# A change to a kernel

A Trainium2 kernel in raw Bass. Each change is traced through the code before it is run; then its result is given, and at the end why.

## The inputs

The reference program's inputs, by name, type and shape:

~~~text
x: float32 [8, 256, 256]
ctx_1024: float32 [8, 77, 256]
L0_attn_mem: float32 [64, 256]
L0_attn_wq: float32 [256, 256]
L0_attn_wk: float32 [256, 256]
L0_attn_wv: float32 [256, 256]
L0_attn_wo: float32 [256, 256]
L0_attn_w1: float32 [1024, 256]
L0_attn_b1: float32 [1024]
L0_attn_w2: float32 [256, 1024]
L0_attn_b2: float32 [256]
L0_attn_lin1: float32 [256, 256]
L0_attn_lin2: float32 [256, 256]
L0_attn_alpha: float32 []
L0_attn_theta: float32 []
L0_xattn_Wq: float32 [256, 256]
L0_xattn_bq: float32 [256]
L0_xattn_Wk: float32 [256, 256]
L0_xattn_bk: float32 [256]
L0_xattn_Wv: float32 [256, 256]
L0_xattn_bv: float32 [256]
L0_xattn_Wo: float32 [256, 256]
L0_xattn_bo: float32 [256]
L0_ffn_router_w: float32 [256, 8]
L0_ffn_router_b: float32 [8]
L0_ffn_routed_w1: float32 [8, 256, 128]
L0_ffn_routed_w3: float32 [8, 256, 128]
L0_ffn_routed_w2: float32 [8, 128, 256]
L0_ffn_shared_w1: float32 [2, 256, 128]
L0_ffn_shared_w3: float32 [2, 256, 128]
L0_ffn_shared_w2: float32 [2, 128, 256]
L1_attn_q_proj: float32 [16, 256, 16]
L1_attn_k_proj: float32 [16, 256, 16]
L1_attn_v_proj: float32 [16, 256, 16]
L1_attn_q_bias: float32 [16, 1, 16]
L1_attn_k_bias: float32 [16, 1, 16]
L1_attn_v_bias: float32 [16, 1, 16]
L1_attn_ln1_g: float32 [256]
L1_attn_ln1_b: float32 [256]
L1_attn_ln2_g: float32 [256]
L1_attn_ln2_b: float32 [256]
L1_attn_ff1_w: float32 [256, 512]
L1_attn_ff1_b: float32 [512]
L1_attn_ff2_w: float32 [512, 256]
L1_attn_ff2_b: float32 [256]
L1_xattn_Wq1: float32 [16, 256, 16]
L1_xattn_bq1: float32 [16, 16]
L1_xattn_Wk1: float32 [16, 256, 16]
L1_xattn_bk1: float32 [16, 16]
L1_xattn_Wv1: float32 [16, 256, 16]
L1_xattn_bv1: float32 [16, 16]
L1_xattn_Wo1: float32 [256, 256]
L1_xattn_bo1: float32 [256]
L1_xattn_Wq2: float32 [16, 256, 16]
L1_xattn_bq2: float32 [16, 16]
L1_xattn_Wk2: float32 [16, 256, 16]
L1_xattn_bk2: float32 [16, 16]
L1_xattn_Wv2: float32 [16, 256, 16]
L1_xattn_bv2: float32 [16, 16]
L1_xattn_Wo2: float32 [256, 256]
L1_xattn_bo2: float32 [256]
L1_ffn_kernel: bfloat16 [256, 256]
L1_ffn_input_scale: float32 [1]
L1_ffn_kernel_scale: float32 [1]
L1_ffn_bias: bfloat16 [256]
L2_attn_w_qkv: float32 [192, 256]
L2_attn_w_out: float32 [256, 64]
L2_xattn_Wq: float32 [256, 256]
L2_xattn_bq: float32 [256]
L2_xattn_Wk: float32 [256, 256]
L2_xattn_bk: float32 [256]
L2_xattn_Wv: float32 [256, 256]
L2_xattn_bv: float32 [256]
L2_xattn_Wo: float32 [256, 256]
L2_xattn_bo: float32 [256]
L2_ffn_gamma_x: float32 [256]
L2_ffn_gamma_slot: float32 [256]
L2_ffn_slot_embeds: float32 [8, 128, 256]
L2_ffn_w1: float32 [256, 1024]
L2_ffn_w2: float32 [1024, 256]
L3_attn_Wa: float32 [256, 256]
L3_attn_ba: float32 [256]
L3_attn_Wb: float32 [256, 256]
L3_attn_bb: float32 [256]
L3_attn_Wc: float32 [256, 256]
L3_attn_bc: float32 [256]
L3_attn_gamma: float32 [256]
L3_attn_beta: float32 [256]
L3_attn_h0: float32 [1, 256]
L3_xattn_fm_w: float32 [16, 16]
L3_xattn_fm_b: float32 [16]
L3_xattn_fc_w: float32 [256, 512]
L3_xattn_fc_b: float32 [256]
L3_ffn_cn_w1: float32 [256, 256]
L3_ffn_cn_b1: float32 [256]
L3_ffn_cn_w2: float32 [256, 128]
L3_ffn_cn_b2: float32 [128]
L3_ffn_cn_w3: float32 [128, 64]
L3_ffn_cn_b3: float32 [64]
L3_ffn_cn_w4: float32 [64, 1]
L3_ffn_cn_b4: float32 [1]
L3_ffn_gc_w1: float32 [256, 128]
L3_ffn_gc_b1: float32 [128]
L3_ffn_gc_w2: float32 [128, 64]
L3_ffn_gc_b2: float32 [64]
L3_ffn_gc_w3: float32 [64, 1]
L3_ffn_gc_b3: float32 [1]
L3_ffn_adaptive_range: float32 [1]
~~~

## The kernel

This version passes the check below. Parts that the changes do not touch are left out, as marked.

~~~python
from contextlib import ExitStack
import concourse.bass as bass
from concourse import mybir
F32 = mybir.dt.float32
BF16 = mybir.dt.bfloat16
U32 = mybir.dt.uint32
I32 = mybir.dt.int32
ALU = mybir.AluOpType
ACT = mybir.ActivationFunctionType
AX = mybir.AxisListType.X
P = 128
B, SEQ, D = 8, 256, 256
TILES = B * SEQ // P
SPARE = 4
KC = D // P
# ... lines 16 to 24 left out
SLOTS, E_SLOT_HID = 1024, 1024
TOPK = 32
NH1 = 64
LN_EPS = 1e-5
# ... lines 29 to 68 left out
def Bag(**things):
    return type("Bag", (), things)
def places(fields):
    at, out = 0, {}
# ... lines 73 to 76 left out
COMMON = ("done", "dve_step", "z", "zT_ps", "zT", "qkv_ps", "q", "kv", "s_ps", "s_sb", "prob", "probT_ps", "probT_a",
          "probT_v", "o_ps", "raw", "back_ps", "o", "oT_ps", "oT", "out_ps", "ctx")
class SignalPool:
    def __init__(self, nc, ctx):
        self.nc, self.ctx, self.sems, self.raised, self.own = nc, ctx, {}, {}, {}
# ... lines 82 to 87 stand in the diff
        sems = self.sems.setdefault(name, [])
        while len(sems) < n:
# ... lines 90 to 92 left out
class Signals:
    def __init__(self, pool, stage, trips, lanes, ahead=(), **per):
        self.stage, self.trips, self.lanes, self.per = stage, trips, lanes, per
        at = {n: pool.called(stage, n) for n in per}
        self.sems = {n: pool.lanes(at[n], lanes) for n in per}
        self.before = [(sem, value) for n in ("done", "zT") if n in pool.sems
                       for sem, value in zip(pool.sems[n], pool.raised[n]) if value]
        self.base = {n: list(pool.raised[at[n]]) for n in per}
        for n, k in per.items():
            for lane in range(lanes):
                pool.raised[at[n]][lane] += trips * k + (n in ahead)
        self.ends = [pool.raised["done"][lane] for lane in (0, 1)]
    def up(self, name, lane=0):
        return self.sems[name][lane], 1
    def at(self, name, lane, trip, n):
        k = self.per[name]
        assert n <= k, (self.stage, name, n, k)
        return self.sems[name][lane], trip * k + (self.base[name][lane] + n)
class Chain:
    def __init__(self, eng, sig, lane, trip, name="dve_step"):
        self.eng, self.sig, self.lane, self.trip, self.name, self.n = eng, sig, lane, trip, name, 0
    def link(self, ins):
        self.n += 1
        ins.then_inc(*self.sig.up(self.name, self.lane))
        self.eng.wait_ge(*self.sig.at(self.name, self.lane, self.trip, self.n))
    def close(self):
        assert self.n == self.sig.per[self.name], (self.sig.stage, self.n)
# ... lines 120 to 122 left out
class Carve:
    def __init__(self, tensor, size):
        self.tensor, self.size, self.at = tensor, size, 0
    def take(self, *shape, dt=None):
        n = 1
        for s in shape:
            n *= s
        words = n if dt is None else (n + 1) // 2
        ap = self.tensor[:, self.at:self.at + words]
        self.at += words
        assert self.at <= self.size, (self.at, self.size)
        if dt is not None:
            ap = ap.bitcast(dt)
        if len(shape) == 2:
            ap = ap.rearrange("p (a b) -> p a b", a=shape[0])
        if len(shape) == 3:
            ap = ap.rearrange("p (a b c) -> p a b c", a=shape[0], b=shape[1])
        return ap
def enter(k, eng, sig):
    for sem, value in sig.before:
        eng.wait_ge(sem, value)
    sem, value = k.loaded[sig.stage]
    if value:
        eng.wait_ge(sem, value)
def hold(k, eng, name):
    eng.sem_inc(k.held[name], 1)
# ... lines 149 to 154 left out
def w_of(k, stage, name, rows=None):
    at, n = k.pack[stage][name]
# ... lines 157 to 159 left out
    at, n = k.rows[stage][name]
    return k.rowslot[stage][0:1, at:at + n]
def spread_of(k, stage, name):
    at, n = k.spread[stage][name]
    return k.slot[stage][:, at:at + n]
def col_of(k, name, c=0, parts=P):
    at, _ = k.colpos[name]
    return k.cols[0:parts, at + c:at + c + 1]
# ... lines 168 to 171 left out
    at, n = k.maskpos[name]
    return k.masks[:, at:at + n]
RSQRT_STEPS = 10
RSQRT_GUESS = float(0x5F3759DF)
def rsqrt(k, link, y, v, t):
    dve = k.nc.vector
    link(dve.tensor_scalar(y.bitcast(I32), v.bitcast(I32), -0.5, RSQRT_GUESS, ALU.mult, ALU.add))
    for _ in range(3):
        link(dve.scalar_tensor_tensor(t, y, -0.5, y, ALU.mult, ALU.mult))
        link(dve.tensor_tensor(t, t, v, ALU.mult))
        link(dve.scalar_tensor_tensor(y, t, 1.5, y, ALU.add, ALU.mult))
def layernorm(k, ch, src, dst, st):
    v = k.nc.vector
    for t in (0, 1):
        ins = v.bn_stats(st[:, 6 * t:6 * t + 6], src[:, t, :])
    ch.link(ins)
    hold(k, ch.eng, "vector")
    for t in (0, 1):
        ins = v.bn_aggr(st[:, 12 + 2 * t:14 + 2 * t], st[:, 6 * t:6 * t + 6])
    ch.link(ins)
    ch.link(v.tensor_scalar(st[:, 16:18], st[:, 13:16:2], LN_EPS, None, ALU.add))
    rsqrt(k, ch.link, st[:, 18:20], st[:, 16:18], st[:, 20:22])
    for t in (0, 1):
# ... lines 195 to 205 stand in the diff
    hold(k, dve, "vector")
    for t in (0, 1):
        k.nc.vector.bn_stats(k.stats[:, bass.ds((tile + t) * 6, 6)], k.xs[:, bass.ds(tile + t, 1), :].squeeze(1))
def norms_vector(k, dve, s):
    v = k.nc.vector
    ch = Chain(dve, s.sig, 0, 0)
    hold(k, dve, "vector")
    of = lambda t: k.stats[:, 6 * (SPARE + t):6 * (SPARE + t + 1)]
    for t in range(TILES - s.fresh, TILES):
        ins = v.bn_stats(of(t), k.xs[:, SPARE + t, :])
    if s.fresh:
        ch.link(ins)
    else:
        dve.wait_ge(*s.ready)
    hold(k, dve, "vector")
    for t in range(TILES):
        ins = v.bn_aggr(k.norm[:, t, :], of(t))
# ... lines 223 to 228 stand in the diff
    norm, rstd = k.norm[:, tiles, :], k.rstd[:, tiles]
    for t in (0, 1):
        ins = k.nc.vector.tensor_scalar(dst[:, t, :], x[:, t, :], norm[:, t, 0:1], rstd[:, t:t + 1], ALU.subtract,
                                        ALU.mult)
    return ins
def ln_vector(k, dve, sig, lane, trip, buf):
    dve.wait_ge(*sig.at("done", lane, trip, 0))
    hold(k, dve, "vector")
    ln_apply(k, trip, lane, 2, buf.z).then_inc(*sig.up("z", lane))
def transpose_z_tensor(k, pe, sig, lane, trip, src, out):
    for c in range(KC):
        for t in (0, 1):
            ins = k.nc.tensor.transpose(out[:, (2 * c + t) * P:(2 * c + t + 1) * P], src[:, t, c * P:(c + 1) * P],
                                        k.ident[:, :])
    return ins
# ... lines 244 to 246 left out
        ins = k.nc.tensor.matmul(out, lhsT, rhs, start=start and i == 0, stop=i == n - 1)
    if row is not None:
        ins = k.nc.tensor.matmul(out, k.ones[0:1, 0:out.shape[0]], row, start=False, stop=True)
    return ins
def proj_feature(k, out, w, src, cols, n):
    return products(k, out, [(w[:, c, cols:cols + n], src[:, c, :]) for c in range(KC)])
def proj_token(k, out, src, t, w, row=None, kc=KC):
    return products(k, out, [(src[:, c, t:t + P], w[:, c, :]) for c in range(kc)], row)
def zT_tensor(k, pe, sig, trip, bufs, at=1):
    for lane, buf in enumerate(bufs):
        pe.wait_ge(*sig.at("z", lane, trip, 1))
        transpose_z_tensor(k, pe, sig, lane, trip, buf.z, bank(k, lane, at)).then_inc(*sig.up("zT_ps", lane))
def zT_scalar(k, act, sig, trip, bufs, at=1):
    for lane, buf in enumerate(bufs):
        act.wait_ge(*sig.at("zT_ps", lane, trip, 1))
        k.nc.scalar.activation(buf.zT.rearrange("p c t -> p (c t)"), bank(k, lane, at), ACT.Copy)\
            .then_inc(*sig.up("zT", lane))
def lane_buffers(k, lanes=2):
    c = Carve(k.arena, k.arena_size)
    bufs = []
    for _ in range(lanes):
        bufs.append(Bag(z=c.take(2, D), zT=c.take(KC, SEQ), st=c.take(22)))
    return c, bufs
LO, HI = 0, 4
def narrow(p, causal, w="", wide=False):
    return Bag(p=p, causal=causal, rounds=3 if causal else 2, nk=P if causal else CTX, w=w, wide=wide,
               vw=PAD if wide else VW, scale=1.0 / 16.0 if wide else 0.25)
def step(a, n, at):
    return Bag(a=a, n=n, at=at % 2)
# ... lines 276 to 281 left out
def narrow_buffers(c, st, causal, zs=1):
    keys = 2 * (SEQ if causal else CTX)
    return Bag(stage=st, z=[c.take(2, D) for _ in range(zs)], zT=c.take(KC, SEQ), qT=[c.take(KC, SEQ) for _ in (0, 1)],
               kT=[c.take(KC, keys) for _ in (0, 1)], v=[c.take(1 + causal, H, VW) for _ in (0, 1)],
               m=c.take(2, 4, 4), rest=c.take(2, 4, 4), parts=c.take(2, 4, PAD, dt=BF16), mT=c.take(SEQ, dt=BF16),
               prob=c.take(4, 4 * SEQ), prob1=c.take(4, 512 * causal), raw=c.take(4, SEQ), rec=c.take(2, H),
               o=c.take(2, D))
def keys_of(s, u):
    return s.kT[u.at][:, :, 0:2 * (SEQ if u.a.causal else CTX)]
def after(eng, s, u, name, i=1):
    if u is not None:
        eng.wait_ge(*s.sig.at(u.a.p + name, 0, u.n, i))
# ... lines 294 to 335 left out
def pair_tops_vector(k, dve, s, u, r):
    src = k.ps[:, HI:HI + 4, :]
    if not u.a.causal:
        out, src = s.m[:, r], src[:, :, 0:4 * CTX].rearrange("p i (j f) -> p i j f", j=4)
    elif r == 0:
        out, src = s.m[:, 0], src.rearrange("p i (j f) -> p i j f", j=4)
    else:
        out, src = s.m[:, 1, :, 2 * r - 2:2 * r], src.rearrange("p i (j f) -> p i j f", j=2)
    after(dve, s, u, "s_ps", r + 1)
    k.nc.vector.tensor_reduce(out, src, AX, ALU.max).then_inc(*s.sig.up(u.a.p + "top"))
def split_tops_vector(k, dve, s, u):
    v = k.nc.vector
    part = lambda i: s.parts[:, :, :, i:12:3]
# ... lines 349 to 357 left out
def turn_tops_tensor(k, pe, s, u, b, at=0):
# ... lines 359 to 361 left out
        ins = k.nc.tensor.transpose(out[:, t * P:(t + 1) * P], s.parts[:, t].rearrange("p i r -> p (i r)"),
                                    k.identb[:, :])
    ins.then_inc(*s.sig.up(u.a.p + "mT_ps"))
def turn_tops_scalar(k, act, s, u, b, at=0):
    after(act, s, u, "mT_ps")
    k.nc.scalar.activation(s.mT, k.ps[:, b, at:at + P].bitcast(BF16), ACT.Copy).then_inc(*s.sig.up(u.a.p + "mT"))
# ... lines 368 to 387 left out
    every, later, first, second = slice(0, SEQ), slice(P, SEQ), slice(0, P), slice(P, SEQ)
    if not u.a.causal:
        ins = turned_pair(k, s, u, r, every, slice(0, CTX), 0, True)
# ... lines 391 to 398 left out
        ins = turned_pair(k, s, u, r - 1, every, first, 0, False)
# ... lines 400 to 415 left out
        at = j % 2 * SEQ
# ... lines 417 to 451 left out
def flat(tile):
    return tile.rearrange("p c t -> p (c t)")
# ... lines 454 to 478 left out
        ins = proj_feature(k, k.ps[:, b, c * SEQ:(c + 1) * SEQ], w_of(k, s.stage, "wk" + u.a.w, KC), s.zT, c * P, P)
# ... lines 480 to 487 left out
        ins = proj_token(k, k.ps[:, b, t * D:(t + 1) * D], s.zT, t * P, w_of(k, s.stage, "wv" + u.a.w, KC))
# ... lines 489 to 496 left out
        ins = proj_feature(k, k.ps[:, b, c * SEQ:(c + 1) * SEQ], w_of(k, s.stage, "wq" + u.a.w, KC), src, c * P, P)
# ... lines 498 to 501 left out
        ins = k.nc.scalar.activation(s.qT[u.at][:, c, :], k.ps[:, b, c * SEQ:(c + 1) * SEQ], ACT.Identity,
                                     bias=col_of(k, f"{s.stage}_bq{u.a.w}", c))
    ins.then_inc(*s.sig.up(u.a.p + "q"))
def turned_z_tensor(k, pe, s, u, b):
    after(pe, s, u, "z")
    turn_tensor(k, s.z[u.n % len(s.z)], k.ps[:, b, :]).then_inc(*s.sig.up(u.a.p + "zT_ps"))
def turned_z_scalar(k, act, s, u, b):
    after(act, s, u, "zT_ps")
    k.nc.scalar.activation(flat(s.zT), k.ps[:, b, :], ACT.Copy).then_inc(*s.sig.up(u.a.p + "zT"))
# ... lines 511 to 514 left out
        ins = k.nc.vector.tensor_scalar(s.z[u.n % len(s.z)][:, t % 2, :], k.xs[:, SPARE + t, :], k.norm[:, t, 0:1],
                                        k.rstd[:, t:t + 1], ALU.subtract, ALU.mult)
    ins.then_inc(*s.sig.up(u.a.p + "z"))
def token_out_tensor(k, s, src, w, b, kc=KC):
    for t in (0, 1):
        ins = proj_token(k, k.ps[:, b, t * D:(t + 1) * D], src, t * P, w, None, kc)
    return ins
def batch_stats_vector(k, dve, s, n):
# ... lines 523 to 525 left out
        ins = k.nc.vector.bn_stats(k.stats[:, 6 * (SPARE + t):6 * (SPARE + t + 1)], k.xs[:, SPARE + t, :])
    ins.then_inc(*s.sig.up("stats"))
# ... lines 528 to 544 left out
    at = lambda i: steps[i] if 0 <= i < len(steps) else None
# ... lines 546 to 549 left out
    s.oT, s.norms = c.take(KC, SEQ), norms_plan(k, st)
    a = narrow("", False)
    s.steps = [step(a, n, n) for n in range(B)]
    s.sig = Signals(k.signals, st, B, 1, z=1, zT_ps=1, zT=1, oT_ps=1, oT=1, out_ps=1, biased=1, done=1, stats=1,
                    **narrow_signals(a))
    k.stats_ready[st] = s.sig.at("stats", 0, B - 1, 1)
    return s
def L2_xattn_tensor(k, pe, s):
    enter(k, pe, s.sig)
    first = s.steps[0]
# ... lines 560 to 563 left out
    for p in range(B + 1):
        now, last, older, soon, _ = neighbours(s.steps, p)
        if now:
# ... lines 567 to 572 stand in the diff
            pair_scores_tensor(k, pe, s, now, last, 1)
        if soon:
            after(pe, s, older, "done")
# ... lines 576 to 581 stand in the diff
            turned_scores_tensor(k, pe, s, now, 0)
        if last:
            after(pe, s, last, "o")
            after(pe, s, soon, "kv")
            turn_tensor(k, s.o, k.ps[:, 2, :]).then_inc(*s.sig.up("oT_ps"))
        if soon:
# ... lines 588 to 596 stand in the diff
    enter(k, act, s.sig)
    turned_z_scalar(k, act, s, s.steps[0], 3)
    query_scalar(k, act, s, s.steps[0], 3)
    for p in range(B + 1):
# ... lines 601 to 606 stand in the diff
            turn_tops_scalar(k, act, s, now, 3)
            turned_probs_scalar(k, act, s, now, 0)
        if last:
            after(act, s, last, "oT_ps")
            k.nc.scalar.activation(flat(s.oT), k.ps[:, 2, :], ACT.Copy).then_inc(*s.sig.up("oT"))
        if soon:
# ... lines 613 to 618 stand in the diff
    constants_vector(k, s)
    norms_vector(k, dve, s.norms)
# ... lines 621 to 623 left out
    for p in range(B + 1):
        now, last, _, soon, later = neighbours(s.steps, p)
# ... lines 626 to 630 left out
            context_kv_vector(k, dve, s, soon, 2)
        if last:
# ... lines 633 to 638 stand in the diff
    enter(k, pool, s.sig)
    for n in range(B):
# ... lines 641 to 679 left out
    return Bag(st=c.take(2, 6), mv=c.take(2, 2), var=c.take(2), rstd=c.take(2), t=c.take(2), z=c.take(2, D),
               zb=c.take(KC, SEQ, dt=BF16), u=c.take(KC * SEQ), power=c.take(KC * SEQ), near=c.take(KC * SEQ),
               q=c.take(KC, SEQ, dt=BF16), y=c.take(2, D, dt=BF16), kernel=c.take(KC, D, dt=BF16), scale=c.take(1),
               **{n: c.take(2) for n in ("r", "rh", "rl", "sh", "sl", "e", "part", "r1", "r2")})
def fp8_times(s):
    cross = [u for u in s.steps if not u.a.causal]
    last = len(s.steps)
# ... lines 687 to 705 left out
def fp8_turn_scalar(k, act, s, u):
    experts(act, s, u, "zT_ps")
    k.nc.scalar.activation(flat(s.f.zb), k.ps[:, 3, :], ACT.Copy).then_inc(*s.sig.up("f_zT"))
# ... lines 709 to 714 left out
        ins = proj_token(k, k.ps[:, 2, t * D:(t + 1) * D], s.f.q, t * P, s.f.kernel)
# ... lines 716 to 721 left out
def fp8_done_vector(k, dve, s, u):
    v, f, x = k.nc.vector, s.f, x_at(k, u.n)
    experts(dve, s, u, "out_ps")
    v.tensor_scalar(flat(f.y), k.ps[:, 2, :], f.scale, None, ALU.mult).then_inc(*s.sig.up("f_scaled"))
# ... lines 726 to 737 left out
    st = "L1_xattn"
    c = Carve(k.arena, k.arena_size)
    s = narrow_buffers(c, st, True)
    s.oT, s.hT, s.norms = c.take(KC, SEQ), [c.take(KC, SEQ) for _ in (0, 1)], norms_plan(k, st)
# ... lines 742 to 744 left out
    s.steps = [step(kind, n, p) for p, (kind, n) in enumerate(order)]
    s.sig = Signals(k.signals, st, B, 1, oT_ps=1, oT=1, hT_ps=1, hT=1, c_oT_ps=1, c_oT=1, out_ps=1, biased=1, c_done=1,
                    done=1, stats=1, **narrow_signals(a), **narrow_signals(b), **fp8_signals())
    s.ready = Signals(k.signals, st, 1, 1, f_prep=27, f_kernel=1)
    k.stats_ready["L1_ffn"] = s.sig.at("stats", 0, B - 1, 1)
    return s
def L1_xattn_tensor(k, pe, s):
    enter(k, pe, s.sig)
    first = s.steps[0]
# ... lines 754 to 758 left out
    for p in range(len(s.steps) + 2):
        now, last, older, soon, _ = neighbours(s.steps, p)
# ... lines 761 to 770 left out
        if older and older.a.causal:
            pe.wait_ge(*s.sig.at("hT", 0, older.n, 1))
# ... lines 773 to 794 left out
        elif soon:
# ... lines 796 to 799 left out
            pe.wait_ge(*s.sig.at("hT", 0, soon.n, 1))
# ... lines 801 to 823 left out
def L1_xattn_scalar(k, act, s):
# ... lines 825 to 828 left out
    for p in range(len(s.steps) + 2):
# ... lines 830 to 847 left out
        if last and last.a.causal:
# ... lines 849 to 852 left out
            ins.then_inc(*s.sig.up("hT"))
# ... lines 854 to 857 left out
def L1_xattn_vector(k, dve, s):
# ... lines 859 to 867 left out
    prep = Chain(dve, s.ready, 0, 0, "f_prep")
# ... lines 869 to 959 left out
def left_scalar(k, act, s, u, t):
    after(act, s, u, "s_ps", t + 1)
    k.nc.scalar.activation(s.left[t], k.ps[:, HI:HI + 4, 0:4 * CTX], ACT.Copy).then_inc(*s.sig.up("x_left"))
# ... lines 963 to 1004 left out
def context_kv_scalar(k, act, s, u, b, first):
    after(act, s, u, "kv_ps")
    if first:
        src = cut(k.ps[:, b, 0:2 * P], chunk=KC)
        for c in range(KC):
            for ab in (0, 1):
                ins = k.nc.scalar.activation(s.kT[u.at][:, c, ab * CTX:(ab + 1) * CTX], src[:, c, 0:CTX], ACT.Identity,
                                             scale=col_of(k, "halves", ab), bias=s.kb[:, c, ab:ab + 1])
# ... lines 1013 to 1069 left out
def L0_selected_tensor(k, pe, s):
# ... lines 1071 to 1081 left out
    pe.wait_ge(*k.loaded["L0_ffn"])
# ... lines 1083 to 1141 left out
def expert_gated_scalar(k, act, s, u, j):
# ... lines 1143 to 1147 left out
    else:
        for e in (0, 1):
            ins = k.nc.scalar.activation(f.h3[i][:, e * EH:(e + 1) * EH], h[:, e * EH:(e + 1) * EH], ACT.Copy,
                                         scale=f.gate[:, t, 2 * g + e:2 * g + e + 1])
# ... lines 1152 to 1631 left out
def group_prob_scalar(k, act, s, n, g):
# ... lines 1633 to 1637 left out
    k.nc.scalar.activation(s.prob[at % PROBS], k.ps[:, base:base + 3, :].rearrange("p b f -> p (b f)"), ACT.Exp,
                           scale=NH1 ** -0.5).then_inc(*s.sig.up("prob"))
# ... lines 1640 to 1918 left out
SC = SLOTS // P
SH_HALF = SLOTS // 2
# ... lines 1921 to 2084 left out
def window_oT_scalar(k, act, s, u):
# ... lines 2086 to 2088 left out
    dst = s.oT.rearrange("p c (t q) -> p c t q", t=2)[:, :, 0:tiles, 0:u.rows]
# ... lines 2090 to 2207 left out
def grad_eT_scalar(k, act, s, g):
    late(act, g, "eT_ps")
    k.nc.scalar.activation(s.eT[g.i][:, :, 0:g.rows], cut(k.ps[:, 5 + 2 * g.i, 0:KC * P], c=KC)[:, :, 0:g.rows],
                           ACT.Copy).then_inc(*g.sig.up("eT"))
# ... lines 2212 to 2306 left out
def L0_attn_tensor(k, pe, s):
# ... lines 2308 to 2366 left out
    pe.wait_ge(*s.gg.at("summed", 0, TILES - 1, 1))
# ... lines 2368 to 2370 left out
    k.nc.tensor.matmul(k.ps[:, 1, 0:D], s.ones, s.e_sum, start=True, stop=True).then_inc(*s.update.up("db_ps"))
# ... lines 2372 to 2389 left out
def L0_attn_scalar(k, act, s):
# ... lines 2391 to 2426 left out
    for n in range(B + 1):
        last = n - 1 if n else None
        for i in range(4):
# ... lines 2430 to 2433 left out
            if i == 1:
                act.wait_ge(*s.memory.at("swaT_ps", 0, last, 1))
                k.nc.scalar.activation(flat(s.swaT), k.ps[:, 0, :], ACT.Copy).then_inc(*s.memory.up("swaT"))
            if i == 2:
# ... lines 2438 to 2442 left out
                k.nc.scalar.activation(flat(s.omT), k.ps[:, 0, :], ACT.Copy).then_inc(*s.memory.up("omT"))
# ... lines 2444 to 2465 left out
def L0_attn_vector(k, dve, s, x_loaded, const_loaded, n_const):
# ... lines 2467 to 2488 left out
    dve.wait_ge(*k.loaded["L0_attn"])
# ... lines 2490 to 2551 left out
def L0_attn_gpsimd(k, pool, s):
    pool.wait_ge(*s.setup.at("ready", 0, 0, 1))
    grad_sums_gpsimd(k, pool, s, tile_of(s, None))
    for t in range(TILES):
# ... lines 2556 to 2559 left out
        k.nc.gpsimd.tensor_tensor(s.g1, s.g1, s.swa_all[:, 2 * n:2 * n + 2, :], ALU.mult).then_inc(*s.memory.up("gated"))
        pool.wait_ge(*s.memory.at("gated", 0, n, 1))
        k.nc.gpsimd.tensor_tensor(x, x, s.g1, ALU.add).then_inc(*s.memory.up("merged"))
# ... lines 2563 to 2583 stand in the diff
                  g_z=1, g_zT_ps=1, g_zT=1, g_ab_ps=1, g_a=1, g_b=1, g_c_ps=1, g_c=1, g_o=1, g_out_ps=1,
                  g_step=34, done=1, stats=1)
# ... lines 2586 to 2599 stand in the diff
        n = 8 * half + j
        if n >= 2:
            pe.wait_ge(*s.sig.at("hid", 0, e, n - 1))
        elif n == 0:
            pe.wait_ge(*s.sig.at("slots", 0, e, 1))
# ... lines 2605 to 2609 left out
        proj_feature(k, k.ps[:, 4 + j % 2, :], w1, s.buf.slotsT[:, :, half * 512:(half + 1) * 512], j * P, P)\
# ... lines 2611 to 2624 left out
def combined_tensor(k, pe, s, e):
    for name, n in (("proc", 2), ("combT_a", 1), ("combT_v", 1)):
        pe.wait_ge(*s.sig.at(name, 0, e, n))
    for t in (0, 1):
        ins = products(k, k.ps[:, 6, t * D:(t + 1) * D],
                       [(s.buf.combT[:, n, t * P:(t + 1) * P], s.buf.out[:, n, :]) for n in range(SC)])
    ins.then_inc(*s.sig.up("out_ps"))
def slot_zT_tensor(k, pe, s, f):
    pe.wait_ge(*s.sig.at("z", 0, f, 1))
# ... lines 2634 to 2645 stand in the diff
                                    k.ident[:, :])
    return ins
def logits_turn_tensor(k, pe, s, f):
    pe.wait_ge(*s.sig.at("l", 0, f, 1))
    for t in (0, 1):
        ins = to_token_tensor(k, s.buf.l.rearrange("p (n t) -> p n t", n=SC), t)
    ins.then_inc(*s.sig.up("l_ps"))
def dispatch_turn_tensor(k, pe, s, f):
    pe.wait_ge(*s.sig.at("disp", 0, f, 1))
# ... lines 2655 to 2658 left out
def slots_tensor(k, pe, s, f):
# ... lines 2660 to 2666 left out
    ins.then_inc(*s.sig.up("slots_ps"))
def combine_turn_tensor(k, pe, s, f):
    pe.wait_ge(*s.sig.at("slots", 0, f, 1))
# ... lines 2670 to 2675 left out
def scan_z_tensor(k, pe, s, n):
    pe.wait_ge(*s.sig.at("g_z", 0, n, 1))
    turn_tensor(k, s.g.zn, k.ps[:, 7, :]).then_inc(*s.sig.up("g_zT_ps"))
# ... lines 2679 to 2691 left out
def scan_out_tensor(k, pe, s, n):
# ... lines 2693 to 2695 left out
    for t in (0, 1):
        for c in range(KC):
            ins = k.nc.tensor.transpose(k.ps[:, 4, (2 * t + c) * P:(2 * t + c + 1) * P],
# ... lines 2699 to 2725 stand in the diff
        if e is not None:
            processed_tensor(k, pe, s, e, 0, 0, 2)
# ... lines 2728 to 2750 left out
def gelu_scalar(k, act, s, e, half, first, last):
    for j in range(first, last):
# ... lines 2753 to 2755 left out
        k.nc.scalar.activation(s.buf.hT[:, j, :], k.ps[:, 4 + j % 2, :], ACT.Gelu).then_inc(*s.sig.up("hid"))
# ... lines 2757 to 2774 left out
    scan_in_scalar(k, s.g.c, 4, ACT.Identity, "L3_attn_bc").then_inc(*s.sig.up("g_c"))
def L2_ffn_scalar(k, act, s):
# ... lines 2777 to 2795 stand in the diff
            scan_z_scalar(k, act, s, n)
            scan_ab_scalar(k, act, s, n)
        if f is not None:
            act.wait_ge(*sig.at("l", 0, f, 1))
            for i in range(SC):
                ins = a(buf.ex[:, i, :], buf.l[:, i * SEQ:(i + 1) * SEQ], ACT.Exp,
                        bias=buf.m[:, i:i + 1], accum_out=buf.m[:, SC + i:SC + i + 1])
            ins.then_inc(*sig.up("ex"))
# ... lines 2804 to 2814 left out
        if f is not None:
            act.wait_ge(*sig.at("dispT_ps", 0, f, 1))
            a(buf.disp[:, 0, :], flat(k.ps[:, 0:2, :]), ACT.Copy).then_inc(*sig.up("dispT_a"))
        if e is not None:
            gelu_scalar(k, act, s, e, 1, 4, 8)
        if f is not None:
            act.wait_ge(*sig.at("slots_ps", 0, f, 1))
            for c in range(KC):
                ins = a(buf.slotsT[:, c, :], flat(k.ps[:, 2 * c:2 * c + 2, :]), ACT.Copy,
                        scale=col_of(k, "L2_ffn_gx", c))
            ins.then_inc(*sig.up("slots"))
# ... lines 2826 to 2828 left out
            a(flat(buf.combT[:, 0:SC // 2, :]), flat(k.ps[:, 0:2, :]), ACT.Copy).then_inc(*sig.up("combT_a"))
# ... lines 2830 to 2878 left out
def scan_done_vector(k, dve, s, n, ch):
# ... lines 2880 to 2883 left out
    ch.close()
    batch_stats_vector(k, dve, s, n)
# ... lines 2886 to 2905 stand in the diff
        if n is not None:
            scan = Chain(dve, sig, 0, n, "g_step")
# ... lines 2908 to 2916 stand in the diff
                .then_inc(*sig.up("disp"))
            dve.wait_ge(*sig.at("l_ps", 0, f, 1))
            v.tensor_reduce(buf.m[:, 2 * SC:2 * SC + 2], k.ps[:, 0:4, :].rearrange("p (t h) f -> p t (h f)", t=2), AX,
                            ALU.max, negate=True).then_inc(*sig.up("cmax"))
# ... lines 2921 to 2924 left out
        if f is not None:
            dve.wait_ge(*sig.at("dispT_ps", 0, f, 1))
            v.tensor_copy(buf.disp[:, 1, :], flat(k.ps[:, 2:4, :])).then_inc(*sig.up("dispT_v"))
# ... lines 2928 to 2941 left out
        if f is not None:
# ... lines 2943 to 2945 left out
            v.tensor_copy(flat(buf.combT[:, SC // 2:SC, :]), flat(k.ps[:, 2:4, :])).then_inc(*sig.up("combT_v"))
# ... lines 2947 to 2988 left out
def features_q_scalar(k, act, s, u, b):
    after(act, s, u, "q_ps")
    k.nc.scalar.activation(s.qT[u.at].rearrange("p (c f) q -> p f c q", f=2),
                           k.ps[:, b:b + 2, :].rearrange("p f (c q) -> p f c q", c=2), ACT.Exp,
                           scale=col_of(k, "sign"), bias=s.bias).then_inc(*s.sig.up("q"))
# ... lines 2994 to 2997 left out
def features_v_scalar(k, act, s, u):
# ... lines 2999 to 3001 left out
    k.nc.scalar.activation(v[:, :, HD:FW], vz, ACT.Exp, scale=-1.0).then_inc(*s.sig.up("kv"))
# ... lines 3003 to 3075 left out
def L3_xattn_scalar(k, act, s):
# ... lines 3077 to 3082 left out
    for p in range(B + 1):
        now, last, _, soon, _ = neighbours(s.steps, p)
        if last:
            pair_raw_scalar(k, act, s, last, 1)
            act.wait_ge(*s.sig.at("sum_ps", 0, last.n, 1))
            k.nc.scalar.activation(s.sums, k.ps[:, 2, 0:SEQ], ACT.Copy).then_inc(*s.sig.up("sum"))
# ... lines 3089 to 3107 left out
def L3_xattn_vector(k, dve, s):
# ... lines 3109 to 3112 left out
    v.tensor_tensor(s.bias, col_of(k, "L3_xattn_bf"), col_of(k, "sign"), ALU.mult).then_inc(*s.ready.up("zeros"))
# ... lines 3114 to 3161 left out
def duo_zT_tensor(k, pe, s, p):
# ... lines 3163 to 3170 left out
    ins.then_inc(*s.start.up("zT_ps"))
# ... lines 3172 to 3253 left out
def second_gelu_scalar(k, act, s, u):
    act.wait_ge(*s.unit.at("h2_ps", 0, u, 1))
    k.nc.scalar.activation(s.h2, k.ps[:, 2, :], ACT.Gelu, bias=col_of(k, "L3_ffn_cb2")).then_inc(*s.unit.up("h2"))
# ... lines 3257 to 3260 left out
def local_coupling_scalar(k, act, s, u):
# ... lines 3262 to 3264 left out
    k.nc.scalar.activation(s.th, k.ps[:, 4, :], ACT.Tanh, bias=s.half_b[:, 0:1], scale=0.5).then_inc(*s.unit.up("tf"))
def duo_zT_scalar(k, act, s, p):
    act.wait_ge(*s.start.at("zT_ps", 0, p, 1))
    k.nc.scalar.activation(s.oT[p][:, 0, :], k.ps[:, turn_banks(p)[0], :], ACT.Copy).then_inc(*s.start.up("zT"))
# ... lines 3269 to 3308 left out
def duo_zT_vector(k, dve, s, p):
    dve.wait_ge(*s.start.at("zT_ps", 0, p, 1))
# ... lines 3311 to 3380 left out
def build(nc, a):
    ctx = ExitStack()
    with ctx:
        sb = lambda name, shape, dt=F32: ctx.enter_context(nc.sbuf_tensor(name, shape, dt))
# ... lines 3385 to 3400 left out
        slots = [sb(f"weights_{i}", [P, slot_size[i]]) for i in (0, 1)]
# ... lines 3402 to 3424 left out
        sem = lambda name: ctx.enter_context(nc.semaphore(name))
        k.held = {e: sem("held_" + e) for e in ("vector", "gpsimd", "tensor")}
        x_loaded, const_loaded, k.mem_loaded = sem("x_loaded"), sem("const_loaded"), sem("mem_loaded")
        slot_loaded = [sem(f"weights_{i}_loaded") for i in (0, 1)]
        total = [0, 0]
        loads = {}
        for i, st in enumerate(STAGES):
            n, m, d = sizes[st]
            loads[st] = (n > 0) + (m > 0) + len(SPREAD.get(st, []))
            total[i % 2] += 16 * loads[st]
            k.loaded[st] = (slot_loaded[i % 2], total[i % 2])
# ... lines 3436 to 3440 left out
        s["L2_attn"] = width_one_plan(k)
        s["L2_xattn"] = turned_plan(k, "L2_xattn")
# ... lines 3443 to 3448 stand in the diff
        ends["L2_ffn"] = [s["L2_ffn"].sig.at("slotted", 0, B - 1, 1)]
        ends["L3_attn"] = [s["L2_ffn"].sig.at("done", 0, B - 1, 1)]
# ... lines 3451 to 3453 left out
        constants = [(k.ctxT, "ctxT"), (k.ident, "ident"), (k.identb, "identb"), (k.pick, "pick"), (k.masks, "masks"), (k.cols, "cols"),
                     (k.ones, "ones"), (k.fp8_kernel_t, "fp8_kernel")]
# ... lines 3456 to 3459 left out
        def _(sp):
            def load(st):
                i = STAGES.index(st)
                if i >= 2:
                    for sem, value in ends[STAGES[i - 2]]:
                        sp.wait_ge(sem, value)
                n, m, _ = sizes[st]
                sem, _ = k.loaded[st]
                if n:
                    sp.dma_start(k.slot[st][:, 0:n], a["w_" + st][:, :]).then_inc(sem, 16)
                if m:
                    sp.dma_start(k.rowslot[st][0:1, row_start[st]:row_start[st] + m], a["r_" + st][:, :])\
                        .then_inc(sem, 16)
                for name in SPREAD.get(st, []):
                    sp.dma_start(spread_of(k, st, name), a[st + "_" + name].unsqueeze(0).broadcast_to([P, D]))\
                        .then_inc(sem, 16)
            sp.dma_start(k.xs[:, SPARE:SPARE + TILES, :], a["x"].rearrange("t p d -> p t d")).then_inc(x_loaded, 16)
# ... lines 3477 to 3483 left out
            for tile, name in constants:
                dst = tile[:, :, :] if name == "ctxT" else tile[:, :]
                src = a[name].rearrange("(c p) t -> p c t", p=P) if name == "ctxT" else a[name][:, :]
                sp.dma_start(dst, src).then_inc(const_loaded, 16)
# ... lines 3488 to 3541 left out
def layouts(i):
# ... lines 3543 to 3655 left out
    ahead = {"self": [seen] * 4, "keyA": [seen.T, all_] * 2, "keyC": [seen.T] * 4,
# ... lines 3657 to 3672 left out
~~~

## The check

Each version is built for the chip and then run in the instruction-level simulator with its race detector on. The run must end, and the outputs must be finite and agree with the reference within bounds. A version can fail by a data race, a semaphore race, a deadlock, NaN or inf, wrong values, a read of memory that it has not written, or a refusal by the build. The simulator fills memory that was never written with NaN and refuses most reads of bytes that still belong to an earlier tile.

## Change 1, to the kernel above

~~~diff
--- before.py
+++ after.py
@@ -82,6 +82,8 @@
     def called(self, stage, name):
         if name in COMMON:
             return name
+        if name.startswith("early_"):
+            return f"{name}_of_{stage}"
         own = self.own.setdefault(stage, {})
         return own.setdefault(name, f"of_stage_{len(own)}")
     def lanes(self, name, n):
@@ -195,11 +197,12 @@
         ins = v.tensor_scalar(dst[:, t, :], src[:, t, :], st[:, 12 + 2 * t:13 + 2 * t], st[:, 18 + t:19 + t],
                               ALU.subtract, ALU.mult)
     return ins
-def norms_plan(k, stage):
+def norms_plan(k, stage, split=0):
     earlier = STAGES[STAGES.index(stage) - 1]
     fresh = 0 if earlier in k.stats_ready else {"L0_attn": TILES, "L3_attn": 2}.get(stage, 4)
-    return Bag(sig=Signals(k.signals, stage, 1, 1, dve_step=2 + (fresh > 0) + RSQRT_STEPS),
-               fresh=fresh, ready=k.stats_ready.get(earlier))
+    return Bag(sig=Signals(k.signals, stage, 1, 1, dve_step=2 + (fresh > 0) + RSQRT_STEPS,
+                           **({"n_step": 2 + RSQRT_STEPS} if split else {})),
+               fresh=fresh, ready=k.stats_ready.get(earlier), split=split)
 def stats_vector(k, dve, sig, lane, trip, lanes=2):
     tile = trip * (2 * lanes) + (2 * lane + SPARE - 2 * lanes)
     dve.wait_ge(*sig.at("done", lane, trip, 0))
@@ -223,6 +226,20 @@
     ch.link(ins)
     ch.link(v.tensor_scalar(k.var, k.norm[:, 0:TILES, 1:2].rearrange("p t o -> p (t o)"), LN_EPS, None, ALU.add))
     rsqrt(k, ch.link, k.rstd[:, 0:TILES], k.var, k.newton)
+    ch.close()
+def norms_part_vector(k, dve, s, part):
+    v = k.nc.vector
+    first, last = (0, s.split) if part == 0 else (s.split, TILES)
+    ch = Chain(dve, s.sig, 0, 0, "n_step" if part else "dve_step")
+    sem, value = s.ready
+    dve.wait_ge(sem, value - (TILES - last) // 2)
+    hold(k, dve, "vector")
+    for t in range(first, last):
+        ins = v.bn_aggr(k.norm[:, t, :], k.stats[:, 6 * (SPARE + t):6 * (SPARE + t + 1)])
+    ch.link(ins)
+    var = k.var[:, first:last]
+    ch.link(v.tensor_scalar(var, k.norm[:, first:last, 1:2].rearrange("p t o -> p (t o)"), LN_EPS, None, ALU.add))
+    rsqrt(k, ch.link, k.rstd[:, first:last], var, k.newton[:, first:last])
     ch.close()
 def ln_apply(k, trip, lane, lanes, dst):
     x, tiles = x_of(k, trip, lane, lanes), bass.ts(trip * lanes + lane, 2)
@@ -567,6 +584,10 @@
             pair_scores_tensor(k, pe, s, now, last, 0)
         if last:
             pair_outputs_tensor(k, pe, s, last, older, 1)
+        if not now:
+            slot_zT_tensor(k, pe, s.ahead, 0)
+        if 5 <= p <= 7:
+            pe.wait_ge(*s.ahead.prep.at("early_seT", 0, 0, p - 4))
         if soon:
             turned_z_tensor(k, pe, s, soon, 3)
         if now:
@@ -576,6 +597,8 @@
             context_kv_tensor(k, pe, s, soon, 2)
         if last:
             pair_back_tensor(k, pe, s, last)
+        if not now:
+            logits_tensor(k, pe, s.ahead, 0, 0, 4)
         if now:
             after(pe, s, soon, "zT")
             turn_tops_tensor(k, pe, s, now, 3)
@@ -588,9 +611,16 @@
             query_tensor(k, s, soon, s.zT, 3)
         if now:
             turned_scores_tensor(k, pe, s, now, 1)
+        if not now:
+            logits_tensor(k, pe, s.ahead, 0, 4, 6)
         if last:
             after(pe, s, last, "oT")
             token_out_tensor(k, s, s.oT, w_of(k, s.stage, "wo", KC), 2).then_inc(*s.sig.up("out_ps"))
+        if not now:
+            logits_tensor(k, pe, s.ahead, 0, 6, 8)
+        if 4 <= p <= 7:
+            after(pe, s, soon, "q")
+            embeds_tensor(k, pe, s.ahead, p - 4)
         if now:
             pair_outputs_tensor(k, pe, s, now, last, 0)
 def L2_xattn_scalar(k, act, s):
@@ -601,6 +631,8 @@
         now, last, _, soon, _ = neighbours(s.steps, p)
         if last:
             pair_raw_scalar(k, act, s, last, 1)
+        if not now:
+            slot_zT_scalar(k, act, s.ahead, 0)
         if soon:
             turned_z_scalar(k, act, s, soon, 3)
         if now:
@@ -613,6 +645,8 @@
             query_scalar(k, act, s, soon, 3)
         if now:
             turned_probs_scalar(k, act, s, now, 1)
+            if 4 <= p <= 7:
+                embeds_scalar(k, act, s.ahead, p - 4)
             pair_raw_scalar(k, act, s, now, 0)
 def L2_xattn_vector(k, dve, s):
     enter(k, dve, s.sig)
@@ -633,6 +667,12 @@
             mean_vector(k, dve, s, last)
         if later:
             turned_z_vector(k, dve, s, later, soon)
+        if 3 <= p <= 4:
+            embeds_vector(k, dve, s.ahead, p - 3)
+        if p == 2:
+            norms_part_vector(k, dve, s.ahead.norms, 0)
+        if 5 <= p <= 6:
+            first_slot_z_vector(k, dve, s.ahead, p - 5)
         if last:
             batch_done_vector(k, dve, s, last.n, 2)
 def L2_xattn_gpsimd(k, pool, s):
@@ -2563,21 +2603,20 @@
 def in_steps(n):
     return n if 0 <= n < B else None
 def slots_plan(k):
-    c, bufs = lane_buffers(k, 1)
-    buf = bufs[0]
+    c = Carve(k.arena, k.arena_size)
+    buf = Bag(hT=c.take(E_SLOT_HID // P, SH_HALF), slotsT=c.take(KC, SLOTS), out=c.take(SC, D), disp=c.take(2, SLOTS))
+    buf.z, buf.zT = c.take(2, D), c.take(KC, SEQ)
     buf.seT, buf.norm, buf.slots = c.take(KC, SLOTS), c.take(3 * SC), w_of(k, "L2_ffn", "slots", SC)
     buf.ex = c.take(SC, SEQ)
-    buf.disp = c.take(2, SLOTS)
     buf.l = c.take(2 * SLOTS)
     buf.combT = c.take(SC, SEQ)
-    buf.slotsT, buf.hT, buf.out = c.take(KC, SLOTS), c.take(E_SLOT_HID // P, SH_HALF), c.take(SC, D)
     buf.m, buf.rec = c.take(2 * SC + 4), c.take(2)
     buf.zn, buf.sq = c.take(2, D), c.take(2, D)
     g = Bag(st=c.take(2, 6), mv=c.take(2, 2), var=c.take(2), rstd=c.take(2), t=c.take(2), z=c.take(2, D), zn=c.take(2, D),
             zT=c.take(KC, SEQ), a=c.take(KC, SEQ), b=c.take(KC, SEQ), c=c.take(KC, SEQ), prod=c.take(KC, SEQ),
             sum=c.take(KC, SEQ), ones=c.take(SEQ))
-    norms = norms_plan(k, "L2_ffn")
-    prep = Signals(k.signals, "L2_ffn", 1, 1, se=1, seT_ps=1, seT=1, dve_step=k.steps["slots_prep"])
+    norms = norms_plan(k, "L2_ffn", 2)
+    prep = Signals(k.signals, "L2_ffn", 1, 1, early_se=1, early_seT_ps=4, early_seT=4, dve_step=k.steps["slots_prep"])
     sig = Signals(k.signals, "L2_ffn", B, 1, z=1, zT_ps=1, zT=1, lT_ps=1, ex=1, l=1, l_ps=1, cmax=1, comb=1,
                   disp=1, dispT_ps=1, dispT_a=1, dispT_v=1, slots_ps=1, slots=1, combT_ps=1, combT_a=1, combT_v=1,
                   hid_ps=16, hid=16, proc_ps=2, proc=2, out_ps=1, slotted=1, dve_step=k.steps["L2_ffn"],
@@ -2586,14 +2625,60 @@
     k.stats_ready["L3_attn"] = sig.at("stats", 0, B - 1, 1)
     return Bag(norms=norms, buf=buf, g=g, prep=prep, sig=sig)
 def rms_vector(k, ch, src, dst, squares, st, n):
+    rms_sums_vector(k, ch, src, squares, st, n)
+    return rms_scale_vector(k, ch, src, dst, st, n)
+def rms_sums_vector(k, ch, src, squares, st, n):
     v = k.nc.vector
     ch.link(v.tensor_tensor(squares, src, src, ALU.mult))
     ch.link(v.tensor_reduce(st[:, 0:n], squares, AX, ALU.add))
+def rms_scale_vector(k, ch, src, dst, st, n):
+    v = k.nc.vector
     rsqrt(k, ch.link, st[:, n:2 * n], st[:, 0:n], st[:, 2 * n:3 * n])
     ch.link(v.tensor_scalar(st[:, n:2 * n], st[:, n:2 * n], 1e12, None, ALU.min))
     for i in range(n):
         ins = v.tensor_scalar(dst[:, i, :], src[:, i, :], st[:, n + i:n + i + 1], float(D) ** 0.5, ALU.mult, ALU.mult)
     return ins
+def logits_bank(f):
+    return 4 if f == 0 else 0
+def embeds_vector(k, dve, s, part):
+    buf, v = s.buf, k.nc.vector
+    if part == 0:
+        s.embeds = Chain(dve, s.prep, 0, 0)
+        dve.wait_ge(*k.loaded["L2_ffn"])
+        v.memset(buf.m, 0.0)
+        v.memset(s.g.ones, 1.0)
+        rms_sums_vector(k, s.embeds, buf.slots, buf.ex.rearrange("p n t -> p (n t)").rearrange("p (n d) -> p n d", n=SC),
+                        buf.norm, SC)
+    else:
+        rms_scale_vector(k, s.embeds, buf.slots, buf.slots, buf.norm, SC).then_inc(*s.prep.up("early_se"))
+        s.embeds.close()
+def embeds_tensor(k, pe, s, i):
+    pe.wait_ge(*s.prep.at("early_se", 0, 0, 1))
+    c, half = i // 2, i % 2
+    for n in range(4):
+        ins = k.nc.tensor.transpose(k.ps[:, 3, n * P:(n + 1) * P], s.buf.slots[:, 4 * half + n, c * P:(c + 1) * P],
+                                    k.ident[:, :])
+    ins.then_inc(*s.prep.up("early_seT_ps"))
+def embeds_scalar(k, act, s, i):
+    c, half = i // 2, i % 2
+    act.wait_ge(*s.prep.at("early_seT_ps", 0, 0, i + 1))
+    k.nc.scalar.activation(s.buf.seT[:, c, half * 512:(half + 1) * 512], k.ps[:, 3, :], ACT.Copy,
+                           scale=col_of(k, "L2_ffn_gs", c)).then_inc(*s.prep.up("early_seT"))
+def first_slot_z_vector(k, dve, s, part):
+    buf = s.buf
+    if part == 0:
+        s.first = Chain(dve, s.sig, 0, 0)
+        hold(k, dve, "vector")
+        s.first.link(ln_apply(k, 0, 0, 1, buf.z))
+        rms_sums_vector(k, s.first, buf.z, buf.sq, buf.norm, 2)
+    else:
+        rms_scale_vector(k, s.first, buf.z, buf.zn, buf.norm, 2).then_inc(*s.sig.up("z"))
+def slot_zT_scalar(k, act, s, f):
+    act.wait_ge(*s.sig.at("zT_ps", 0, f, 1))
+    for c in range(KC):
+        ins = k.nc.scalar.activation(s.buf.zT[:, c, :], k.ps[:, logits_bank(f), c * SEQ:(c + 1) * SEQ], ACT.Copy,
+                                     scale=col_of(k, "L2_ffn_gx", c))
+    ins.then_inc(*s.sig.up("zT"))
 def hidden_tensor(k, pe, s, e, half, first, last):
     w1 = w_of(k, "L2_ffn", "w1", KC)
     for j in range(first, last):
@@ -2634,12 +2719,18 @@
     if f:
         pe.wait_ge(*s.sig.at("combT_a", 0, f - 1, 1))
         pe.wait_ge(*s.sig.at("combT_v", 0, f - 1, 1))
-    transpose_z_tensor(k, pe, s.sig, 0, f, s.buf.zn, k.ps[:, 0, :]).then_inc(*s.sig.up("zT_ps"))
-def logits_tensor(k, pe, s, f):
-    pe.wait_ge(*s.sig.at("zT", 0, f, 1))
-    for n in range(SC):
-        ins = proj_feature(k, k.ps[:, n // 2, n % 2 * SEQ:(n % 2 + 1) * SEQ], s.buf.seT, s.buf.zT, n * P, P)
-    ins.then_inc(*s.sig.up("lT_ps"))
+    transpose_z_tensor(k, pe, s.sig, 0, f, s.buf.zn, k.ps[:, logits_bank(f), :])\
+        .then_inc(*s.sig.up("zT_ps"))
+def logits_tensor(k, pe, s, f, first=0, last=8):
+    if first == 0:
+        pe.wait_ge(*s.sig.at("zT", 0, f, 1))
+        if f == 0:
+            pe.wait_ge(*s.prep.at("early_seT", 0, 0, 4))
+    for n in range(first, last):
+        ins = proj_feature(k, k.ps[:, logits_bank(f) + n // 2, n % 2 * SEQ:(n % 2 + 1) * SEQ], s.buf.seT, s.buf.zT, n * P,
+                           P)
+    if last == SC:
+        ins.then_inc(*s.sig.up("lT_ps"))
 def to_token_tensor(k, src, t):
     for n in range(SC):
         ins = k.nc.tensor.transpose(k.ps[:, 2 * t + n // 4, n % 4 * P:(n % 4 + 1) * P], src[:, n, t * P:(t + 1) * P],
@@ -2699,27 +2790,19 @@
                                         s.g.b[:, c, t * P:(t + 1) * P], k.ident[:, :])
     ins.then_inc(*s.sig.up("g_out_ps"))
 def L2_ffn_tensor(k, pe, s):
-    buf, tr = s.buf, k.nc.tensor.transpose
     enter(k, pe, s.prep)
-    pe.wait_ge(*s.prep.at("se", 0, 0, 1))
-    for n in range(SC):
-        for c in range(KC):
-            ins = tr(k.ps[:, 2 * c + n // 4, n % 4 * P:(n % 4 + 1) * P], buf.slots[:, n, c * P:(c + 1) * P],
-                     k.ident[:, :])
-    ins.then_inc(*s.prep.up("seT_ps"))
-    pe.wait_ge(*s.prep.at("seT", 0, 0, 1))
     pe.wait_ge(*k.loaded["L3_attn"])
     for step in range(B + 2):
         e, f, n = in_steps(step - 1), in_steps(step), in_steps(step - 2)
         if e is not None:
             hidden_tensor(k, pe, s, e, 0, 0, 4)
-        if f is not None:
+        if f:
             slot_zT_tensor(k, pe, s, f)
         if e is not None:
             hidden_tensor(k, pe, s, e, 0, 4, 8)
         if n is not None:
             scan_z_tensor(k, pe, s, n)
-        if f is not None:
+        if f:
             logits_tensor(k, pe, s, f)
         if n is not None:
             scan_ab_tensor(k, pe, s, n)
@@ -2777,19 +2860,12 @@
     sig, buf, a = s.sig, s.buf, k.nc.scalar.activation
     flat = lambda ap: ap.rearrange("p b f -> p (b f)")
     enter(k, act, s.prep)
-    act.wait_ge(*s.prep.at("seT_ps", 0, 0, 1))
-    for c in range(KC):
-        ins = a(buf.seT[:, c, :], flat(k.ps[:, 2 * c:2 * c + 2, :]), ACT.Copy, scale=col_of(k, "L2_ffn_gs", c))
-    ins.then_inc(*s.prep.up("seT"))
     for step in range(B + 2):
         e, f, n = in_steps(step - 1), in_steps(step), in_steps(step - 2)
         if e is not None:
             gelu_scalar(k, act, s, e, 0, 0, 4)
-        if f is not None:
-            act.wait_ge(*sig.at("zT_ps", 0, f, 1))
-            for c in range(KC):
-                ins = a(buf.zT[:, c, :], k.ps[:, 0, c * SEQ:(c + 1) * SEQ], ACT.Copy, scale=col_of(k, "L2_ffn_gx", c))
-            ins.then_inc(*sig.up("zT"))
+        if f:
+            slot_zT_scalar(k, act, s, f)
         if e is not None:
             gelu_scalar(k, act, s, e, 0, 4, 8)
         if n is not None:
@@ -2886,20 +2962,14 @@
 def L2_ffn_vector(k, dve, s):
     sig, buf, v = s.sig, s.buf, k.nc.vector
     flat = lambda ap: ap.rearrange("p b f -> p (b f)")
-    prep = Chain(dve, s.prep, 0, 0)
     enter(k, dve, s.prep)
-    norms_vector(k, dve, s.norms)
-    v.memset(buf.m, 0.0)
-    v.memset(s.g.ones, 1.0)
-    rms_vector(k, prep, buf.slots, buf.slots, buf.out, buf.norm, SC).then_inc(*s.prep.up("se"))
-    dve.wait_ge(*s.prep.at("seT", 0, 0, 1))
-    prep.close()
     for step in range(B + 2):
         e, f, n = in_steps(step - 1), in_steps(step), in_steps(step - 2)
-        if f is not None:
+        if f == 0:
+            ch = s.first
+        elif f is not None:
             ch = Chain(dve, sig, 0, f)
-            if f:
-                dve.wait_ge(*sig.at("slots_ps", 0, f - 1, 1))
+            dve.wait_ge(*sig.at("slots_ps", 0, f - 1, 1))
             hold(k, dve, "vector")
             ch.link(ln_apply(k, f, 0, 1, buf.z))
             rms_vector(k, ch, buf.z, buf.zn, buf.sq, buf.norm, 2).then_inc(*sig.up("z"))
@@ -2908,9 +2978,11 @@
             scan_z_vector(k, dve, s, n, scan)
         if f is not None:
             dve.wait_ge(*sig.at("lT_ps", 0, f, 1))
-            v.tensor_reduce(buf.m[:, 0:SC], k.ps[:, 0:4, :].rearrange("p b (c t) -> p (b c) t", c=2), AX, ALU.max,
-                            negate=True)
-            v.tensor_copy(buf.l, flat(k.ps[:, 0:4, :])).then_inc(*sig.up("l"))
+            logits = k.ps[:, logits_bank(f):logits_bank(f) + 4, :]
+            v.tensor_reduce(buf.m[:, 0:SC], logits.rearrange("p b (c t) -> p (b c) t", c=2), AX, ALU.max, negate=True)
+            v.tensor_copy(buf.l, flat(logits)).then_inc(*sig.up("l"))
+            if f == 0:
+                norms_part_vector(k, dve, s.norms, 1)
             dve.wait_ge(*sig.at("ex", 0, f, 1))
             ch.link(v.reciprocal(buf.m[:, SC:2 * SC], buf.m[:, SC:2 * SC]))
             v.tensor_tensor(buf.ex, buf.ex, buf.m[:, SC:2 * SC].unsqueeze(2).broadcast_to([P, SC, SEQ]), ALU.mult)\
@@ -3443,6 +3515,7 @@
         s["L2_ffn"] = slots_plan(k)
         s["L3_xattn"] = features_plan(k)
         s["L3_ffn"] = coupling_plan(k)
+        s["L2_xattn"].ahead = s["L2_ffn"]
         ends = {st: [(sem, value) for sem, value in zip(s[st].sig.sems["done"], s[st].sig.ends) if value]
                 for st in s if st != "L0_xattn"}
         ends["L0_ffn"] = [s["L0_xattn"].sig.at("done", 0, B - 1, 1)]
~~~

### Trace

1. Hunks in order.
 - `called`: names starting `early_` get a private semaphore.
 - `norms_plan`: optional `n_step`, `split`.
 - `norms_part_vector`: tiles 0:2 or 2:16 of `k.norm`, `k.var`, `k.rstd`, `k.newton`.
 - `L2_xattn_tensor`: at p=8 `slot_zT_tensor` and logits in three pieces (banks 4-7); at p=4..7 `embeds_tensor` (bank 3); at p=5..7 waits on `early_seT`.
 - `L2_xattn_scalar`: `embeds_scalar` at p=4..7, `slot_zT_scalar` at p=8.
 - `L2_xattn_vector`: norms part 0 at p=2, embeds at p=3,4, first z at p=5,6.
 - `slots_plan`: carve order changed; `se`, `seT_ps`, `seT` become `early_*`.
 - `rms_vector` is split; new helpers; `logits_bank(0)=4`.
 - `L2_ffn_*`: prep removed, f=0 partly skipped, norms part 1 after `l`.
 - `build`: sets `ahead`.

2. Arena. `hT` 8·512=4096, `slotsT` 2048, `out` 2048 and `disp` 2048 fill words 0:10240, and no early step touches them. Then `z` sits at 10240, `zT` at 10752, `seT` at 11264, with norm, ex, l and m beyond. The same pieces are carved as before, so the total is unchanged. Does L2_xattn reach past 10240? Known pieces: `prob` 4096, `raw` 1024, `qT` 1024, and `zT`, `o`, `oT` 512 each, 7680 in all; `z`, `kT`, `v` and small ones follow. CTX, VW and the `zs` argument are left out. With CTX 64, VW 17 and zs=2 the sum is about 10112. That bound cannot be completed from the printed lines; the reordering fits it.

3. Norms part 0 at p=2. `value - (16-2)//2` = base+8-7 = base+1, batch 0's `stats`, due from `batch_done_vector` at p=1 (body partly left out). Does overwriting `k.norm` tiles 0,1 harm L2_xattn? At p=2 `later` is step 4, tiles 8,9; batch 0's z was made earlier on this engine, ahead of the batch 0 `stats` that vector has just waited for. Links: aggr 1, add 1, rsqrt 1+9, total 12 = `2 + (fresh > 0) + RSQRT_STEPS` with fresh 0. Part 1 also makes 12 on `n_step`. Counts agree with `close`.

4. `dve_step` is common and cumulative. Bases are made in the order norms, prep, sig; use is p=2, then p=3/4, then p=5 onward. Prep: 2 sums + 10 rsqrt + 1 min = 13, as the removed block linked. `s.first` links 1+2 at p=5 and 11 at p=6, then L2_ffn continues it as `ch`. If `narrow_signals` held a `dve_step`, the bases would shift; its body is left out, and `narrow_signals(a)` and `(b)` are merged into one call, with users prefixing `u.a.p`.

5. Embeds. At p=3 vector waits `k.loaded["L2_ffn"]`; adjacent stages use opposite weight slots and this load waits only for L2_attn's end. Squares go to `ex`, 8·256=2048 words, matching `n=SC`. Scaling in place raises `early_se` at p=4. PE waits for it before the transposes. `norm` is reused at p=5 and p=6 in 0:6, while the scaling read 8:16; the linked steps consumed the rest.

6. Bank 3. At p=4..6 `after(pe, s, soon, "q")` covers scalar's read of the query. At p=7 `soon` is None: does anything still read bank 3? The top transposes were read by `turn_tops_scalar`, whose `mT` the turned scores need before PE reaches embeds. The next writer, `turned_z_tensor` at p=5,6, follows waits for `early_seT` 1 and 2; p=7 waits for 3. Four transposes of 128 fp32 fill 2 KiB exactly. Scalar takes i=0..3 at p=4..7, the order PE issues them. No cycle: vector's p=4 embeds needs nothing PE issues after them.

7. Banks 4-7 at p=8. PE issues `pair_outputs_tensor(last, older, 1)` first; to read batch 7's probabilities it depends on scalar having finished the turned scores, themselves after vector's tops. In steady state `pair_scores_tensor(now, 0)` writes HI just before those outputs, so the outputs do not live there. `slot_zT_tensor` then writes bank 4; scalar reads it and raises `zT`; logits wait for `zT` and `early_seT` 4 before overwriting. Pieces 0:4, 4:6, 6:8 land in banks 4-5, 6, 7. Back, oT and out banks (2 shown for the last two) stay separate; the back bank is left out.

8. Common `z`, `zT_ps`, `zT`. L2_xattn's last `z` comes at p=5 (`later`=7), the new one at p=6, both vector. Last `zT_ps` and `zT` are at p=6, the new ones at p=8, each by the same engine. Cumulative values stay in order.

9. `lT_ps` is not `early_`, yet PE raises it at p=8. L2_ffn's own names begin `n_step` → of_stage_0, `lT_ps` → of_stage_1. L2_xattn's begin `biased` → 0, `stats` → 1. So `stats` (vector) and `lT_ps` (PE) share one semaphore and overlap: batch 7's `stats` and f=0's `lT_ps` are unordered. Can a wait be met wrongly? `lT_ps` waits base+9, needing all eight `stats` and the PE increment, in either order. `stats` ≥ base+8 is waited only in norms part 1, on vector after the base+9 wait. The base+1 wait at p=2 precedes any `lT_ps`, because PE needs vector's p=6 `z`. The next `lT_ps`, f=1, follows vector's f=1 `z`, after these waits. The increments behind each wait are determinate, though a detector insisting on ordered increments could object.

10. `n_step` on of_stage_0 follows all eight `biased`: vector has completed batch 7 and passed `enter`. No wrong value there.

11. Removed block. Its `seT` waits are replaced by the wait in `logits_tensor` at f=0. L2_ffn still enters with `done` and `loaded` waits before writing words 0:10240. f=0's turned logits go to banks 0-3 after `l`, which also releases 4-7 before hidden e=0. Part 1 reads the stats of tiles 2:16 in step 0 (part 0 read those of tiles 0,1); scan's `batch_stats_vector` rewrites stats only from step 2. `ln_apply` for f=1 uses tiles 2,3, ready by then.

12. First z reads xs batch 0 at p=5; batch 0's `done` and stats came at p=1, and norms were linked at p=2. `memset` of `m` and `ones` hits later regions only.

13. Weighing: no certain fault is found. The riskiest new access is PE's early `lT_ps` on the semaphore of `stats`; the base+9 wait ahead of `norms_part_vector(k, dve, s.norms, 1)` closes it. Next is the unseen L2_xattn arena extent. The forecast is a pass, with a semaphore race as the main alternative.

Verdict before the run: it passes the check (chance of passing: 70 in 100).

### Result

The version passed the check. It also gave the right result on a Trainium2 chip.

## Why change 1 passed

A near version deadlocked:

~~~text
DeadlockException: Deadlock detected!
simulate(): machine quiescent with 32 timeline(s) still parked — deadlock:
  core 0 I-12818: parked on SemWait { wait: SyncWait { sync_type: semaphore, id: 112, ant_name: Some("of_stage_1_0"), wait_mode: sem_ge_imm, wait_value: Some(42), wait_reg: None }, receive_overhead_ns: 29 }
  core 0 I-1300: parked on SemWait { wait: SyncWait { sync_type: semaphore, id: 133, ant_name: Some("z_0"), wait_mode: sem_ge_imm, wait_value: Some(40), wait_reg: None }, receive_overhead_ns: 35 }
[cut]
~~~

From that version to this one (the hunks that bear on the fault; one other is left out):

~~~diff
--- before.py
+++ after.py
@@ -83,4 +83,6 @@
         if name in COMMON:
             return name
+        if name.startswith("early_"):
+            return f"{name}_of_{stage}"
         own = self.own.setdefault(stage, {})
         return own.setdefault(name, f"of_stage_{len(own)}")
@@ -586,5 +588,5 @@
             slot_zT_tensor(k, pe, s.ahead, 0)
         if 5 <= p <= 7:
-            pe.wait_ge(*s.ahead.prep.at("seT", 0, 0, p - 4))
+            pe.wait_ge(*s.ahead.prep.at("early_seT", 0, 0, p - 4))
         if soon:
             turned_z_tensor(k, pe, s, soon, 3)
@@ -2615,5 +2617,5 @@
             sum=c.take(KC, SEQ), ones=c.take(SEQ))
     norms = norms_plan(k, "L2_ffn", 2)
-    prep = Signals(k.signals, "L2_ffn", 1, 1, se=1, seT_ps=4, seT=4, dve_step=k.steps["slots_prep"])
+    prep = Signals(k.signals, "L2_ffn", 1, 1, early_se=1, early_seT_ps=4, early_seT=4, dve_step=k.steps["slots_prep"])
     sig = Signals(k.signals, "L2_ffn", B, 1, z=1, zT_ps=1, zT=1, lT_ps=1, ex=1, l=1, l_ps=1, cmax=1, comb=1,
                   disp=1, dispT_ps=1, dispT_a=1, dispT_v=1, slots_ps=1, slots=1, combT_ps=1, combT_a=1, combT_v=1,
@@ -2649,18 +2651,18 @@
                         buf.norm, SC)
     else:
-        rms_scale_vector(k, s.embeds, buf.slots, buf.slots, buf.norm, SC).then_inc(*s.prep.up("se"))
+        rms_scale_vector(k, s.embeds, buf.slots, buf.slots, buf.norm, SC).then_inc(*s.prep.up("early_se"))
         s.embeds.close()
 def embeds_tensor(k, pe, s, i):
-    pe.wait_ge(*s.prep.at("se", 0, 0, 1))
+    pe.wait_ge(*s.prep.at("early_se", 0, 0, 1))
     c, half = i // 2, i % 2
     for n in range(4):
         ins = k.nc.tensor.transpose(k.ps[:, 3, n * P:(n + 1) * P], s.buf.slots[:, 4 * half + n, c * P:(c + 1) * P],
                                     k.ident[:, :])
-    ins.then_inc(*s.prep.up("seT_ps"))
+    ins.then_inc(*s.prep.up("early_seT_ps"))
 def embeds_scalar(k, act, s, i):
     c, half = i // 2, i % 2
-    act.wait_ge(*s.prep.at("seT_ps", 0, 0, i + 1))
+    act.wait_ge(*s.prep.at("early_seT_ps", 0, 0, i + 1))
     k.nc.scalar.activation(s.buf.seT[:, c, half * 512:(half + 1) * 512], k.ps[:, 3, :], ACT.Copy,
-                           scale=col_of(k, "L2_ffn_gs", c)).then_inc(*s.prep.up("seT"))
+                           scale=col_of(k, "L2_ffn_gs", c)).then_inc(*s.prep.up("early_seT"))
 def first_slot_z_vector(k, dve, s, part):
     buf = s.buf
~~~

The easiest place to break is the first wait on the work moved forward. Both `Signals` objects are planned in stage order, and a base is everything earlier stages will ever raise on that semaphore. In the near version `n_step` takes `of_stage_0` and `se` takes `of_stage_1`, the name that L2_xattn's `stats` holds (`biased` has `of_stage_0`). So `pe.wait_ge(*s.prep.at("se", 0, 0, 1))` asked for all eight `stats` plus one. The message shows a wait on `of_stage_1_0` for 42, so the base was 41, or 33 before L2_xattn.

At p=4 only batches 0 to 3 can have raised `stats`: with `se` that is at most 38. The later ones need tensor work queued behind this wait, so nothing moves. That this parked wait is tensor's `se` wait is likely, since the message names no engine; the wait on `z_0` for 40 is likely a consequence.

`if name.startswith("early_"):` returns a name private to the stage, so `early_se`, `early_seT_ps` and `early_seT` start from base 0 and are met at 1 to 4. `lT_ps` now lands on `of_stage_1`, but its base+9 wait sits in L2_ffn, after vector has issued all eight `stats`. The deciding rule is in the code of `called` and `base`.

The trace in hindsight. The outcome was right. Step 9 came closest: it worked out the shared `of_stage_1` and the planned base, and showed that the `lT_ps` wait comes late enough. It never applied that to the three early signals; step 1 only noted a private semaphore, so the line that prevents the deadlock was not credited. Step 2 is false in "The same pieces are carved as before, so the total is unchanged": `st=c.take(22)` is gone, so the total falls by 22 words. Its 10112 rested on guessed CTX, VW and `zs`; steps 3, 4 and 7 leaned partly on left-out bodies. The pass settles step 9's doubt about the detector and shows no arena overlap that the check catches.

To carry over. When work of a later stage is moved into an earlier one and semaphores are reused by position with cumulative bases, check for each moved wait whether its base counts increments that the earlier stage has yet to make behind that wait.
